# A change to a kernel

A Trainium2 kernel in raw Bass. Each change is traced through the code before it is run; then its result is given, and at the end why.

## The inputs

From the reference program:

~~~python
kernel_name = 'mk_adaln_attn_ffn_d2_seqx_r8_6e4ce1'
~~~

The reference program's inputs, by name, type and shape:

~~~text
x: float32 [8, 256, 128]
cond_1024: float32 [8, 128]
L0_cond_WQ_w: float32 [128, 1024]
L0_cond_WQ_b: float32 [1024]
L0_cond_WK_w: float32 [128, 1024]
L0_cond_WK_b: float32 [1024]
L0_cond_WV_w: float32 [128, 1024]
L0_cond_WV_b: float32 [1024]
L0_cond_WO_w: float32 [1024, 128]
L0_cond_WO_b: float32 [128]
L0_attn_Wqkv: float32 [128, 3072]
L0_attn_Wout: float32 [1024, 128]
L0_attn_bout: float32 [128]
L0_cond2_W_ir: float32 [128, 128]
L0_cond2_W_iz: float32 [128, 128]
L0_cond2_W_in: float32 [128, 128]
L0_cond2_b_ir: float32 [128]
L0_cond2_b_iz: float32 [128]
L0_cond2_b_in: float32 [128]
L0_cond2_W_hr: float32 [128, 128]
L0_cond2_W_hz: float32 [128, 128]
L0_cond2_W_hn: float32 [128, 128]
L0_cond2_b_hn: float32 [128]
L0_ffn_router_w: float32 [8, 128]
L0_ffn_W1: float32 [8, 128, 512]
L0_ffn_b1: float32 [8, 512]
L0_ffn_W2: float32 [8, 512, 128]
L0_ffn_b2: float32 [8, 128]
L1_cond_W: float32 [128, 256]
L1_cond_b: float32 [128]
L1_cond_alpha: float32 [128]
L1_attn_w_q12: float32 [128, 256]
L1_attn_w_k12: float32 [128, 256]
L1_attn_w_v: float32 [128, 128]
L1_attn_lambda_q1: float32 [128]
L1_attn_lambda_k1: float32 [128]
L1_attn_lambda_q2: float32 [128]
L1_attn_lambda_k2: float32 [128]
L1_cond2_weight: float32 [128, 128]
L1_ffn_gate_w: float32 [8, 128]
L1_ffn_wg: float32 [8, 512, 128]
L1_ffn_wu: float32 [8, 512, 128]
L1_ffn_wd: float32 [8, 128, 512]
~~~

## The kernel

This version passes the check below. Parts that the changes do not touch are left out, as marked.

~~~python
from contextlib import ExitStack
import concourse.bass as bass
from concourse import mybir
F32 = mybir.dt.float32
BF16 = mybir.dt.bfloat16
I32 = mybir.dt.int32
ACT = mybir.ActivationFunctionType
ALU = mybir.AluOpType
AX = mybir.AxisListType
P = 128
B, T, D = 8, 256, 128
TOK = B * T
NBLK = TOK // P
HEADS, HD = 16, 64
INNER = HEADS * HD
NC = INNER // P
E = 8
FF = 512
NF = FF // P
CAPACITY = -(-TOK * 5 // (E * 4))
ROWS = {}
# ... lines 22 to 30 left out
def allocate(nc, ctx):
    n = Net()
    def sb(name, shape, dt=F32):
        return ctx.enter_context(nc.sbuf_tensor(name, shape, dt))
    n.sb = sb
    n.xT = sb("xT", [P, TOK])
    n.cols = sb("cols", [P, P])
    n.ident = sb("ident", [P, P])
    n.identb = sb("identb", [P, P], BF16)
    n.gru_w = sb("gru_w", [P, 6, P])
# ... lines 41 to 56 left out
    n.load_experts = ctx.enter_context(nc.semaphore("load_experts"))
# ... lines 58 to 60 left out
def setup(nc, n, a, wq, wk, wv, wo):
# ... lines 62 to 65 left out
    with ExitStack() as local:
        def sem(name):
            return local.enter_context(nc.semaphore(name))
# ... lines 69 to 74 left out
        with nc.Block() as block:
            @block.sync
            def _(sp):
                for name, src in small:
                    r0, k = ROWS[name]
                    sp.dma_start(rows[r0:r0 + k, :], src.rearrange("(r d) -> r d", d=P)).then_inc(n.load_small, 16)
                r0, k = ROWS["b1"]
                sp.dma_start(rows[r0:r0 + k, :], a["L0_ffn_b1"].rearrange("e (c f) -> (e c) f", f=P)).then_inc(n.load_small, 16)
                for name, src in (("cond", "cond_1024"), ("router", "L0_ffn_router_w"), ("gate", "L1_ffn_gate_w")):
                    r0, k = ROWS[name]
                    sp.dma_start(rows[r0:r0 + k, :], a[src]).then_inc(n.load_small, 16)
                r0 = ROWS["b2_0"][0]
# ... lines 87 to 123 left out
def local_attention(nc, n, a, yB, wq, wk, wv, wo, wqkv, wout):
    J = 3
    GB = 2
    W = GB * T
    NG = B // GB
    STEPS = NG * NC
    LAG = NC + 2
    NK = LAG + 2
    R = 32
    HR = HEADS
    SCALE = float(HD) ** -0.5
    with ExitStack() as local:
        def sb(name, shape, dt=F32):
            return local.enter_context(nc.sbuf_tensor(name, shape, dt))
        def ps(name, shape, dt=F32):
            return local.enter_context(nc.psum_tensor(name, shape, dt))
        def sem(name):
            return local.enter_context(nc.semaphore(name))
# ... lines 142 to 168 left out
        y_ps = ps("y_ps", [P, W])
# ... lines 170 to 183 left out
        with nc.Block() as block:
# ... lines 185 to 209 left out
            def _(pe):
# ... lines 211 to 258 left out
                def scores(s, j):
# ... lines 260 to 266 left out
                    at = R * (j + 1)
# ... lines 268 to 369 left out
            def _(act):
# ... lines 371 to 423 left out
                for s in range(STEPS + LAG + 1):
                    after, at = divmod(s, NC)
# ... lines 426 to 439 left out
            def _(dve):
# ... lines 441 to 460 left out
                for dst, src, scale in ((akZ, akT, SCALE), (avZ, avT, 1.0)):
                    for h in range(2):
                        at = slice(HD * h, HD * h + HD)
# ... lines 464 to 506 left out
                def soft_scale(g):
                    dve.wait_ge(soft, 9 * g + 4)
                    if g >= 1:
                        dve.wait_ge(turned, g)
# ... lines 511 to 517 left out
                def part_rest(g):
                    dve.wait_ge(soft, 9 * g + 6)
                    nc.vector.tensor_tensor(rest1[:, :, :], rows, parts[:, :, 0, :], ALU.subtract).then_inc(soft, 1)
# ... lines 521 to 523 left out
                def part_last(g):
                    dve.wait_ge(soft, 9 * g + 8)
                    nc.vector.tensor_tensor(rest2[:, :, :], rest1[:, :, :], parts[:, :, 1, :], ALU.subtract).then_inc(soft, 1)
# ... lines 527 to 546 left out
                for s in range(STEPS + LAG + 1):
                    u = s - LAG
                    after, at = divmod(s, NC)
# ... lines 550 to 580 left out
def linear_attention(nc, n, yB, wqkv, wout):
    SEG = T // P
# ... lines 583 to 585 left out
    W = P + 2
    GROUPS = ((0, 1, 2), (3, 4, 5), (6, 7))
    NG = len(GROUPS)
    with ExitStack() as local:
        def sb(name, shape, dt=F32):
            return local.enter_context(nc.sbuf_tensor(name, shape, dt))
        def ps(name, shape):
            return local.enter_context(nc.psum_tensor(name, shape, F32))
        def sem(name):
            return local.enter_context(nc.semaphore(name))
# ... lines 596 to 614 left out
        turned = sem("l_turned"); turned_kept = sem("l_turned_kept"); out_done = sem("l_out"); added = sem("l_added")
# ... lines 616 to 624 left out
        with nc.Block() as block:
            @block.tensor
            def _(pe):
                pe.wait_ge(n.load_linear, 32)
                def project(b, i):
# ... lines 630 to 640 left out
                    else:
                        at = T * b + P * (j // 2)
# ... lines 643 to 646 left out
                def key_values(b, j):
# ... lines 648 to 650 left out
                    for k, c in enumerate(GROUPS[j]):
                        for i in range(SEG):
                            mm = nc.tensor.matmul(kv_ps[g % 2][:, k, :], kk[b % 2][:, i, P * c:P * c + P],
                                                  vv[b % 2][:, i, c, :], start=(i == 0), stop=(i == SEG - 1))
                    mm.then_inc(kv_done, 1)
                def attend(b, j):
                    i, grp = divmod(j, NG)
                    g = 2 * NG * b + j
                    pe.wait_ge(kv_kept, NG * b + grp + 1)
                    if g >= 2:
                        pe.wait_ge(normed, g - 1)
                    for k, c in enumerate(GROUPS[grp]):
# ... lines 663 to 665 left out
                def turn(b, j):
                    i, half = divmod(j, 2)
                    pe.wait_ge(normed, 2 * NG * b + NG * i + (2, 3)[half])
                    if 4 * b + j >= 1:
                        pe.wait_ge(turned_kept, 4 * b + j)
                    for k in range(4):
                        c = 4 * half + k
                        mm = nc.tensor.transpose(t_ps[:, k, :], heads[:, i, P * c:P * c + P], n.ident[:, :])
                    mm.then_inc(turned, 1)
# ... lines 675 to 708 left out
            def _(act):
                act.wait_ge(const, 1)
                def keep(b, i):
                    if b >= B:
                        return
                    g = PIECES * b + i
                    act.wait_ge(proj_done, g + 1)
                    if i >= ELU:
                        j = i - ELU
                        if b >= 2:
                            act.wait_ge(kv_done, NG * (b - 1))
                        out = vv[b % 2][:, j // 2, 4 * (j % 2):4 * (j % 2) + 4, 0:P]
                        nc.scalar.activation(out, pj[g % 2][:, :].rearrange("p (c f) -> p c f", f=P), ACT.Copy).then_inc(piece_kept, 1)
                        act.wait_ge(piece_kept, g + 1)
                        act.sem_inc(v_kept, 1)
                        return
                    e = ELU * b + i
                    if e >= 2:
                        act.wait_ge(elu_done, e - 1)
                    nc.scalar.activation(ex[e % 2][:, :], pj[g % 2][:, :], ACT.Exp).then_inc(elu_in, 1)
                    nc.scalar.activation(rl[e % 2][:, :], pj[g % 2][:, :], ACT.Relu).then_inc(elu_in, 1)
                    act.wait_ge(elu_in, 2 * (e + 1))
                    act.sem_inc(piece_kept, 1)
                def keep_turned(b, j):
                    i, half = divmod(j, 2)
                    act.wait_ge(turned, 4 * b + j + 1)
                    if b >= 1 and j == 0:
                        act.wait_ge(out_done, b)
                    nc.scalar.activation(headsT[:, 4 * half:4 * half + 4, P * i:P * i + P], t_ps[:, :, :],
                                         ACT.Copy).then_inc(turned_kept, 1)
                for i in range(PIECES):
                    keep(0, i)
                for b in range(B):
                    for i in range(6):
                        keep(b + 1, i)
                    keep_turned(b, 0)
                    keep(b + 1, 6)
                    keep_turned(b, 1)
                    keep(b + 1, 7)
                    keep(b + 1, 8)
                    keep_turned(b, 2)
                    keep(b + 1, 9)
                    keep_turned(b, 3)
                    keep(b + 1, 10)
                    keep(b + 1, 11)
            @block.vector
            def _(dve):
# ... lines 756 to 774 left out
                def keep_key_values(b, j):
                    g, k = NG * b + j, len(GROUPS[j])
                    c = GROUPS[j][0]
# ... lines 778 to 782 left out
                def normalise(b, j):
                    i, grp = divmod(j, NG)
                    g, k, c = 2 * NG * b + j, len(GROUPS[grp]), GROUPS[grp][0]
                    dve.wait_ge(att_done, g + 1)
                    if b >= 1 and j == 0:
                        dve.wait_ge(turned, 4 * b)
# ... lines 789 to 795 left out
                                            ALU.mult).then_inc(normed, 1)
                def add(b):
                    dve.wait_ge(out_done, b + 1)
                    bout = ROWS["bout"][0]
                    x = n.xT[:, :].rearrange("p (t b) -> p b t", b=B)[:, b]
                    nc.vector.scalar_tensor_tensor(x, out_ps[:, :], n.cols[:, bout:bout + 1], n.xB[:, T * b:T * b + T],
                                                   ALU.add, ALU.add).then_inc(added, 1)
                for e in range(ELU):
                    elu(0, e)
                for b in range(B):
                    keep_key_values(b, 0)
                    elu(b + 1, 0)
                    keep_key_values(b, 1)
                    elu(b + 1, 1)
                    keep_key_values(b, 2)
                    for e in range(2, ELU):
                        elu(b + 1, e)
                        normalise(b, e - 2)
                    add(b)
def gru_scan(nc, n, a, hist, w1, w2, diffT, logits):
    G = P // B
    GROUPS = T // G
    JOBS = GROUPS * E
    SEG = T // P
    FILL = 16
    b10, b20, r0 = ROWS["b1"][0], ROWS["b2_0"][0], ROWS["router"][0]
    with ExitStack() as local:
        def sb(name, shape, dt=F32):
            return local.enter_context(nc.sbuf_tensor(name, shape, dt))
        def sem(name):
            return local.enter_context(nc.semaphore(name))
        def ps(name, shape):
            return local.enter_context(nc.psum_tensor(name, shape, F32))
# ... lines 829 to 840 stand in the diff
        top, mark, first_e, choice = sb("g_top", [P, 1]), sb("g_mark", [P, E]), sb("g_first", [P, 1]), sb("g_choice", [P, E])
# ... lines 842 to 848 stand in the diff
        choice_kept = sem("g_choice_kept"); bias_in = sem("g_bias_in"); bias_kept = sem("g_bias_kept"); back_in = sem("g_back_in"); kept = sem("g_kept")
        def gate_slot(pre, s):
            return pre[s // G % 2][:, B * (s % G):B * (s % G) + B]
        def n_slot(s):
            return pre_n[s // G % 2][:, 16 * (s % G):16 * (s % G) + 16]
        def second(ap):
            return ap.rearrange("p (b two) -> p two b", two=2)[:, 1]
        def first(ap):
            return ap.rearrange("p (b two) -> p two b", two=2)[:, 0]
        def at_step(s):
# ... lines 859 to 867 stand in the diff
                sp.dma_start(w1[:, :, :], a["L0_ffn_W1"].rearrange("e d f -> d e f")).then_inc(n.load_experts, 16)
                sp.dma_start(w2[:, :, :, :], a["L0_ffn_W2"].rearrange("e (f p) d -> p e f d", p=P)).then_inc(n.load_experts, 16)
            @block.gpsimd
            def _(pool):
                pool.memset(hist[:, 16 * 40:], 0.0).then_inc(hist_zero, 1)
            @block.tensor
            def _(pe):
                pe.wait_ge(n.load_later, n.later_loads)
                pe.wait_ge(const, 4)
                def inputs(g, i):
                    if g >= 2 and i == 0:
                        pe.wait_ge(state, G * (g - 1) + 1)
                    nv = pre_n[g % 2][:, 0:256].rearrange("p (x two) -> p two x", two=2)
                    rv, zv = pre_r[g % 2][:, 0:P], pre_z[g % 2][:, 0:P]
                    out = (rv, zv, nv[:, 1], nv[:, 0], rv, zv, nv[:, 1])[i]
                    if i < 3:
                        lhsT, rhs = n.gru_w[:, i, :], n.xT[:, P * g:P * g + P]
# ... lines 885 to 963 stand in the diff
            @block.scalar
            def _(act):
                act.preload_act_table(ACT.Sigmoid)
                act.wait_ge(const, 4)
# ... lines 968 to 994 stand in the diff
                V.tensor_scalar(zero_hot[:, :], n.iota8[:, :], 0.0, None, ALU.is_equal).then_inc(const, 1)
                V.memset(hist[:, 0:16 * 40], 0.0).then_inc(const, 1)
                dve.wait_ge(const, 4)
                V.tensor_copy(second(at_step(0)), n.condT).then_inc(state, 1)
                dve.wait_ge(state, 1)
                def choose(g, k):
                    dve.wait_ge(logits_in, g + 1)
# ... lines 1002 to 1010 stand in the diff
                        if g:
                            dve.wait_ge(choice_in, g)
                            dve.wait_ge(summed, E * g)
                        ins = V.scalar_tensor_tensor(choice[:, :], iota_m8[:, :], first_e[:, 0:1], zero_hot[:, :],
                                                     ALU.is_equal, ALU.subtract)
                    ins.then_inc(choosing, 1)
                def add(v):
                    g, e = divmod(v, E)
                    dve.wait_ge(y_in, v + 1)
                    if e == 0:
                        if g:
                            dve.wait_ge(back_in, g)
                        V.tensor_copy(y0[:, :], y_ps)
                        dve.wait_ge(choosing, 4 * (g + 1))
                        V.tensor_scalar(diff[:, :], y_ps, choice[:, 0:1], None, ALU.mult).then_inc(summed, 1)
                    else:
                        dve.wait_ge(summed, v)
                        V.scalar_tensor_tensor(diff[:, :], y_ps, choice[:, e:e + 1], diff[:, :],
                                               ALU.mult, ALU.add).then_inc(summed, 1)
                def keep(g):
                    cols = slice(P * g, P * g + P)
                    dve.wait_ge(back_in, g + 1)
                    V.scalar_tensor_tensor(n.xT[:, cols], turn_ps, n.cols[:, b20:b20 + 1], n.xT[:, cols],
# ... lines 1034 to 1075 stand in the diff
    with ExitStack() as local:
        def sb(name, shape, dt=F32):
            return local.enter_context(nc.sbuf_tensor(name, shape, dt))
        def sem(name):
            return local.enter_context(nc.semaphore(name))
        wide = [P, NBLK, E]
        score, prob, mark, chosen = (sb(k, wide) for k in ("r_score", "r_prob", "r_mark", "r_chosen"))
        top, total, best, first = (sb(k, [P, NBLK]) for k in ("r_top", "r_total", "r_best", "r_first"))
        mine, rest1, rest2 = (sb(k, wide) for k in ("r_mine", "r_rest1", "r_rest2"))
        parts = sb("r_parts", [P, NBLK, 3, E], BF16)
        picks = sb("r_picks", [P, NBLK, 3, E], BF16)
        partsT = sb("r_partsT", [3 * E, TOK], BF16)
        picksT = sb("r_picksT", [3 * E, TOK], BF16)
        iota_m8 = sb("iota_m8", [P, E])
        before = sb("before", [P, P])
        ones = sb("r_ones", [P, P], BF16)
        gt = [sb(f"r_gt{i}", [P, 1024], BF16) for i in range(3)]
        tied = sb("r_tied", [P, P], BF16)
        zeros = sb("r_zeros", [P, NBLK], BF16)
        cum = [sb(f"r_cum{i}", [P, NBLK * E]) for i in range(2)]
        counts = sb("r_counts", [P, 3, NBLK])
        rank, kept = sb("r_rank", [P, NBLK]), sb("r_kept", [P, NBLK])
        diag = sb("r_diag", [P, NBLK, P], BF16)
        added = [sb(f"r_added{i}", [P, 2 * T]) for i in range(4)]
        const = sem("r_const"); step = sem("r_step")
        exp_done = sem("r_exp"); turned = sem("r_turned"); turned_kept = sem("r_turned_kept")
        row_in = sem("row_in"); counted = sem("counted"); final = sem("r_final")
        diag_done = sem("r_diag_done"); spread = sem("r_spread"); totals_in = sem("r_totals"); totals_kept = sem("r_totals_kept"); adding = sem("r_adding"); summed = sem("r_summed"); added_in = sem("r_added_in");
        with ExitStack() as early:
            tp = early.enter_context(nc.psum_tensor("tp", [3 * E, TOK], BF16))
            tq = early.enter_context(nc.psum_tensor("tq", [3 * E, TOK], BF16))
            with nc.Block() as block:
                @block.gpsimd
                def _(pool):
                    pool.memset(before[:, :], 1.0).then_inc(const, 1)
                    pool.tensor_scalar(iota_m8[:, :], n.iota8[:, :], -float(E), None, ALU.add).then_inc(const, 1)
# ... lines 1112 to 1117 left out
                def _(act):
# ... lines 1119 to 1121 left out
                    act.wait_ge(turned, 2)
                    nc.scalar.activation(partsT[:, :], tp[:, :], ACT.Copy).then_inc(turned_kept, 1)
                @block.tensor
                def _(pe):
                    for src, dst, ready in ((picks, tq, 6), (parts, tp, 14)):
                        pe.wait_ge(step, ready)
                        for i in range(NBLK):
                            mm = nc.tensor.transpose(dst[:, P * i:P * i + P],
                                                     src[:, i, :, :].rearrange("p k e -> p (k e)"), n.identb[:, :])
                        mm.then_inc(turned, 1)
                @block.vector
                def _(dve):
                    at = [0]
                    def done(ins):
                        at[0] += 1
                        ins.then_inc(step, 1)
                        dve.wait_ge(step, at[0])
# ... lines 1139 to 1142 left out
                    done(V.tensor_reduce(top[:, :], logits[:, :, :], AX.X, ALU.max))
                    done(V.tensor_tensor(score[:, :, :], logits[:, :, :], per_token(top), ALU.subtract))
                    dve.wait_ge(const, 3)
                    ramp = iota_m8[:, :].unsqueeze(1).broadcast_to(wide)
                    done(V.scalar_tensor_tensor(mark[:, :, :], score[:, :, :], 0.0, ramp, ALU.is_equal, ALU.mult))
                    done(V.tensor_reduce(first[:, :], mark[:, :, :], AX.X, ALU.min))
                    done(V.tensor_tensor(chosen[:, :, :], ramp, per_token(first), ALU.is_equal))
                    done(V.tensor_copy(picks[:, :, :, :], chosen[:, :, :].unsqueeze(2).broadcast_to([P, NBLK, 3, E])))
                    dve.wait_ge(exp_done, 1)
                    done(V.tensor_reduce(total[:, :], prob[:, :, :], AX.X, ALU.add))
# ... lines 1153 to 1155 left out
                    done(V.tensor_tensor(rest1[:, :, :], mine[:, :, :], parts[:, :, 0, :], ALU.subtract))
                    done(V.tensor_copy(parts[:, :, 1, :], rest1[:, :, :]))
                    done(V.tensor_tensor(rest2[:, :, :], rest1[:, :, :], parts[:, :, 1, :], ALU.subtract))
                    done(V.tensor_copy(parts[:, :, 2, :], rest2[:, :, :]))
                    dve.wait_ge(turned, 1)
# ... lines 1161 to 1164 left out
        with ExitStack() as middle:
# ... lines 1166 to 1168 left out
            with nc.Block() as block:
                @block.tensor
                def _(pe):
                    def fill(r):
# ... lines 1173 to 1175 left out
                        for at in range(0, w, 512):
                            mm = nc.tensor.matmul(rows[r % 3][:, at:min(at + 512, w)], picksT[:, P * i:P * i + P],
                                                  partsT[:, c0 + at:c0 + min(at + 512, w)], start=True, stop=True)
# ... lines 1179 to 1184 left out
                    nc.tensor.matmul(later, ones[:, :], zeros[:, :], start=True, stop=False, skip_group_check=True)
                    for r in range(NP):
                        i, c0, w, _ = pieces[r]
                        pe.wait_ge(counted, r + 1)
                        for m in range(c0 // P, (c0 + w) // P):
                            if m > i:
                                nc.tensor.matmul(later[:, m:m + 1], gt[r % 3][:, P * m - c0:P * m - c0 + P], ones[:, 0:1],
                                                 start=False, stop=True, skip_group_check=True)
                        nc.tensor.matmul(later[:, 0:1], ones[:, :], zeros[:, 0:1], start=False, stop=True,
                                         skip_group_check=True).then_inc(summed, 1)
# ... lines 1195 to 1216 left out
                def _(dve):
                    V = nc.vector
                    for r in range(NP):
# ... lines 1220 to 1222 left out
                        if r >= 3:
                            dve.wait_ge(summed, r - 2)
                        if k == 0:
                            if i:
                                dve.wait_ge(final, i)
                            V.scalar_tensor_tensor(tied[:, :], rows[r % 3][:, 0:P], p, before[:, :],
                                                   ALU.is_equal, ALU.mult, accum_out=counts[:, 2, i:i + 1]).then_inc(final, 1)
# ... lines 1230 to 1232 left out
                    V.tensor_reduce(kept[:, :], cum[1][:, :].rearrange("p (i e) -> p i e", e=E), AX.X, ALU.add).then_inc(final, 1)
                    dve.wait_ge(counted, NP)
                    dve.wait_ge(final, NBLK + 1)
                    V.tensor_reduce(rank[:, :], counts[:, :, :].rearrange("p k i -> p i k"), AX.X, ALU.add).then_inc(final, 1)
                    dve.wait_ge(final, NBLK + 2)
                    V.tensor_tensor(rank[:, :], rank[:, :], kept[:, :], ALU.add).then_inc(final, 1)
                    dve.wait_ge(final, NBLK + 3)
                    dve.wait_ge(summed, NP)
                    V.tensor_tensor(rank[:, :], rank[:, :], later, ALU.subtract).then_inc(final, 1)
                    dve.wait_ge(final, NBLK + 4)
                    V.tensor_scalar(kept[:, :], rank[:, :], float(CAPACITY), None, ALU.is_lt).then_inc(final, 1)
                    dve.wait_ge(final, NBLK + 5)
                    for m in range(4):
                        blocks = slice(4 * m, 4 * m + 4)
                        V.tensor_tensor(diag[:, blocks, :], n.identb[:, :].unsqueeze(1).broadcast_to([P, 4, P]),
                                        kept[:, blocks].unsqueeze(2).broadcast_to([P, 4, P]), ALU.mult).then_inc(diag_done, 1)
# ... lines 1249 to 1275 left out
def gate_scan(nc, n, a, s2, qk, vt, wgT, wuT, wdT):
    G = 32
# ... lines 1278 to 1283 left out
    SPAN = 32
    plan, at = {}, 0
    for p in range(T // SPAN - 1):
        at = max(at, SPAN * (p + 1))
# ... lines 1288 to 1293 left out
    with ExitStack() as local:
        def sb(name, shape, dt=F32):
            return local.enter_context(nc.sbuf_tensor(name, shape, dt))
        def sem(name):
            return local.enter_context(nc.semaphore(name))
# ... lines 1299 to 1304 left out
        pre = [local.enter_context(nc.psum_tensor(f"s_pre{i}", [P, 512], F32)) for i in range(2)]
# ... lines 1306 to 1313 left out
        turned = sem("s_turned"); w_kept = sem("w_kept"); const = sem("s_const"); z_in = sem("z_in")
        pre_in = sem("s_pre_in"); gate_done = sem("s_gate"); leaked = sem("leaked")
        arg_done = sem("s_arg"); state = sem("s_state")
        def second(ap):
            return ap.rearrange("p (b two) -> p two b", two=2)[:, 1]
        with nc.Block() as block:
# ... lines 1320 to 1335 left out
            def _(pe):
                for i in range(2):
                    mm = nc.tensor.transpose(w_ps[:, i, :], n.l1w[:, D * i:D * i + D], n.ident[:, :])
                mm.then_inc(turned, 1)
                pe.wait_ge(w_kept, 1)
                pe.wait_ge(const, 2)
                def inputs(g):
                    if g >= 2:
                        pe.wait_ge(state, G * (g - 1) + 1)
                    w = B * G
                    nc.tensor.matmul(pre[g % 2][:, 0:w], wT[:, 1, :], n.xT[:, w * g:w * g + w], start=True, stop=False,
                                     skip_group_check=True)
                    nc.tensor.matmul(pre[g % 2][:, 0:w], n.b_l1[:, :], ones_w[:, :], start=False, stop=False,
                                     skip_group_check=True)
                inputs(0)
                for s in range(T):
                    pe.wait_ge(state, s + 1)
                    at = 8 * (s % G)
                    nc.tensor.matmul(pre[s // G % 2][:, at:at + B], wT[:, 0, :], s2[:, 8 * s:8 * s + B],
                                     start=False, stop=True, skip_group_check=True).then_inc(pre_in, 1)
# ... lines 1356 to 1367 left out
                    if s in plan:
# ... lines 1369 to 1376 left out
                        else:
                            for j in range(2):
                                states = s2[:, B:B + B * P].rearrange("p (t b) -> p b t", b=B)[:, 2 * k + j]
# ... lines 1380 to 1385 left out
            def _(act):
                act.wait_ge(turned, 1)
# ... lines 1388 to 1390 left out
                for s in range(T):
                    act.wait_ge(pre_in, s + 1)
                    nc.scalar.activation(second(gates[s % 2][:, :]), pre[s // G % 2][:, 8 * (s % G):8 * (s % G) + 8],
                                         ACT.Sigmoid).then_inc(gate_done, 1)
                    act.wait_ge(arg_done, s + 1)
                    nc.scalar.activation(s2[:, 8 * s + 8:8 * s + 16], second(targ[s % 2][:, :]), ACT.Tanh).then_inc(state, 1)
# ... lines 1397 to 1432 left out
def diff_attention(nc, n, s2, qk, vt):
    SPAN = 32
# ... lines 1435 to 1437 left out
    SEG = T // P
    UNITS = B * SEG
    with ExitStack() as local:
        def sb(name, shape, dt=F32):
            return local.enter_context(nc.sbuf_tensor(name, shape, dt))
        def ps(name, shape):
            return local.enter_context(nc.psum_tensor(name, shape, F32))
        def sem(name):
            return local.enter_context(nc.semaphore(name))
# ... lines 1447 to 1451 left out
        diff = [sb(f"diff{i}", [P, T]) for i in range(2)]
        diffT = [sb(f"diffT{i}", [P, SEG, P]) for i in range(2)]
# ... lines 1454 to 1456 left out
        ys2, w2, dsum, mod_eps = sb("ys2", [P, B]), sb("w2", [P, D]), sb("dsum", [P, B]), sb("m_eps", [P, 1])
# ... lines 1458 to 1467 left out
        with nc.Block() as block:
# ... lines 1469 to 1476 left out
            def _(pe):
                pe.wait_ge(pre, 1)
                for i, row in enumerate(("lk1", "lk2")):
                    r0 = ROWS[row][0]
# ... lines 1481 to 1484 left out
                for g in range(6):
                    if g >= 2:
                        pe.wait_ge(pj_kept, g - 1)
                    for i in range(2):
# ... lines 1489 to 1492 left out
                        else:
                            states = s2[:, B * (P + 1):B * (T + 1)].rearrange("p (t b) -> p b t", b=B)[:, 2 * (g - 2) + i]
# ... lines 1495 to 1540 left out
            def _(act):
# ... lines 1542 to 1563 left out
                def keep(u):
                    act.wait_ge(t_in, u + 1)
                    if u >= 2:
                        act.wait_ge(o_in, u - 1)
                    nc.scalar.activation(diffT[u % 2][:, :, :], t_ps[u % 2][:, :, :], ACT.Copy).then_inc(t_kept, 1)
# ... lines 1569 to 1588 left out
            def _(dve):
                V = nc.vector
                for i, row in enumerate(("lq1", "lq2")):
                    r0 = ROWS[row][0]
# ... lines 1593 to 1620 left out
                def keep(u):
                    dve.wait_ge(o_in, u + 1)
                    V.tensor_copy(heads[:, u, :], o_ps[u % 2][:, :]).then_inc(o_kept, 1)
# ... lines 1624 to 1643 left out
def sparse_experts(nc, n, mB, mrow, yrow, wgT, wuT, wdT, out):
# ... lines 1645 to 1653 left out
    with ExitStack() as local:
        def sb(name, shape, dt=F32):
            return local.enter_context(nc.sbuf_tensor(name, shape, dt))
        def ps(name, shape, dt=F32):
            return local.enter_context(nc.psum_tensor(name, shape, dt))
        def sem(name):
            return local.enter_context(nc.semaphore(name))
# ... lines 1661 to 1663 left out
        y0, y1 = sb("y_top", [P, NBLK, D]), sb("y_next", [P, NBLK, D])
        val, mark, one, two, both = (sb(k, wide) for k in ("m_val", "m_mark", "m_one", "m_two", "m_both"))
        v1, v2, first, gap, p_exp, p_sum, p_top, p_next = (sb(k, [P, NBLK]) for k in (
            "m_v1", "m_v2", "m_first", "m_gap", "m_exp", "m_sum", "m_ptop", "m_pnext"))
        iota_m8 = sb("m_iota", [P, E])
# ... lines 1669 to 1687 left out
        hid = [sb(f"x_hid{i}", [P, FF]) for i in range(2)]
# ... lines 1689 to 1693 left out
        y_ps = bank_a[:, 0, :]
# ... lines 1695 to 1700 left out
        logits_in = sem("x_logits"); step = sem("x_step"); gap_in = sem("x_gap"); exp_done = sem("x_exp")
# ... lines 1702 to 1710 left out
        with nc.Block() as block:
            @block.tensor
            def _(pe):
# ... lines 1714 to 1755 left out
                def hidden(j):
                    if j >= SLOTS:
                        return
                    e = pe.value_load(owner_i[0:1, j:j + 1], min_val=0, max_val=E - 1)
                    at[j] = e
                    pe.wait_ge(x_kept, j + 1)
                    if j >= 2:
                        pe.wait_ge(hid_done, j - 1)
                    for k, wT in enumerate((wgT, wuT)):
                        nc.tensor.matmul(gu[2 * (j % 2) + k][:, :], xT[j % 3][:, :],
                                         wT[:, bass.ds(e, 1), :].rearrange("p e f -> p (e f)"),
                                         start=True, stop=True).then_inc(gu_in, 1)
# ... lines 1768 to 1783 left out
                at = {}
# ... lines 1785 to 1841 left out
            def _(dve):
                V = nc.vector
                at = [0]
# ... lines 1845 to 1851 left out
                for g in range(4):
                    cols = slice(512 * g, 512 * g + 512)
# ... lines 1854 to 2033 left out
def program(nc, a, out):
    with ExitStack() as ctx:
# ... lines 2036 to 2048 left out
            w1 = mid.enter_context(nc.sbuf_tensor("w1", [P, E, FF], F32))
            w2 = mid.enter_context(nc.sbuf_tensor("w2e", [P, E, NF, D], F32))
            hist = mid.enter_context(nc.sbuf_tensor("hist", [P, 16 * (T + P // B)], F32))
            diffT = mid.enter_context(nc.sbuf_tensor("expert_diff", [P, TOK], F32))
            logits = mid.enter_context(nc.sbuf_tensor("logits", [P, NBLK, E], F32))
# ... lines 2054 to 2058 left out
        with ExitStack() as mid:
            s2 = mid.enter_context(nc.sbuf_tensor("s2", [P, TOK + P], F32))
# ... lines 2061 to 2081 left out
~~~

## The check

Each version is built for the chip and then run in the instruction-level simulator with its race detector on. The run must end, and the outputs must be finite and agree with the reference within bounds. A version can fail by a data race, a semaphore race, a deadlock, NaN or inf, wrong values, a read of memory that it has not written, or a refusal by the build. The simulator fills memory that was never written with NaN and refuses most reads of bytes that still belong to an earlier tile.

## Change 1, to the kernel above

~~~diff
--- before.py
+++ after.py
@@ -829,12 +829,13 @@
         pre_r = [ps(f"pre_r{i}", [P, 512]) for i in range(2)]
         pre_z = [ps(f"pre_z{i}", [P, 512]) for i in range(2)]
         pre_n = [ps(f"pre_n{i}", [P, 512]) for i in range(2)]
-        h_ps = ps("gh_ps", [P, NF, P])
-        y_bank = ps("gy_ps", [P, 4, P])
-        y_ps, turn_ps, diff_ps, logits_ps = (y_bank[:, i, :] for i in range(4))
-        rz = [sb(f"rz{i}", [P, 32]) for i in range(2)]
+        h_bank = ps("gh_ps", [P, 4, P])
+        h_ps, turn_ps, diff_ps = h_bank[:, 0:2, :], h_bank[:, 2, :], h_bank[:, 3, :]
+        logits_ps = turn_ps[:, 0:E]
+        y_ps = ps("gy_ps", [P, 512])[:, 0:P]
+        reset = [sb(f"reset{i}", [P, 16]) for i in range(2)]
         narg = [sb(f"narg{i}", [P, 16]) for i in range(2)]
-        keepz = [sb(f"keepz{i}", [P, 16]) for i in range(2)]
+        fresh = [sb(f"fresh{i}", [P, 16]) for i in range(2)]
         mix = [sb(f"mix{i}", [P, 16]) for i in range(2)]
         hid = [sb(f"ghid{i}", [P, NF, P]) for i in range(2)]
         diff, y0 = sb("g_diff", [P, D]), sb("g_y0", [P, D])
@@ -842,7 +843,7 @@
         choiceT = sb("g_choiceT", [E, P])
         iota_m8, zero_hot = sb("g_iota", [P, E]), sb("g_zero_hot", [P, E])
         const = sem("g_const"); r_pre = sem("r_pre"); z_pre = sem("z_pre"); n_pre = sem("n_pre")
-        r_done = sem("r_done"); z_done = sem("z_done"); narg_done = sem("narg_done"); n_done = sem("n_done"); z_used = sem("z_used")
+        r_done = sem("r_done"); z_done = sem("z_done"); narg_done = sem("narg_done"); n_done = sem("n_done"); mixed = sem("mixed")
         state = sem("state"); hist_zero = sem("hist_zero"); all_logits = sem("all_logits")
         h_in = sem("g_h_in"); h_done = sem("g_h_done"); y_in = sem("g_y_in"); summed = sem("g_summed")
         logits_in = sem("g_logits"); choosing = sem("g_choosing"); choice_in = sem("g_choice_in")
@@ -859,9 +860,8 @@
             return hist[:, 16 * s:16 * s + 16]
         def tokens(g):
             return second(hist[:, 16 * (G * g + 1):16 * (G * (g + 1) + 1)])
-        def jobs_at(s):
-            return divmod(s - G, G)
-        STEPS = T + G + 5
+        HALVES = 2 * JOBS
+        STEPS = T + G + 2
         with nc.Block() as block:
             @block.sync
             def _(sp):
@@ -885,79 +885,72 @@
                     else:
                         lhsT, rhs = n.gru_b[:, i - 3, :], n.ones_row[:, :]
                     nc.tensor.matmul(out, lhsT, rhs, start=(i < 3), stop=False, skip_group_check=True)
-                def hidden(v):
-                    g, e = divmod(v, E)
-                    if v:
-                        pe.wait_ge(h_done, NF * v)
-                    for f in range(NF):
-                        mm = nc.tensor.matmul(h_ps[:, f, :], w1[:, e, P * f:P * f + P], tokens(g), start=True, stop=True)
+                def hidden(u):
+                    v, half = divmod(u, 2)
+                    grp, e = divmod(v, E)
+                    if u == 0:
+                        pe.wait_ge(n.load_experts, 32)
+                    else:
+                        pe.wait_ge(h_done, 2 * u)
+                    for f in (2 * half, 2 * half + 1):
+                        mm = nc.tensor.matmul(h_ps[:, f % 2, :], w1[:, e, P * f:P * f + P], tokens(grp), start=True, stop=True)
                     mm.then_inc(h_in, 1)
-                def output(v):
-                    g, e = divmod(v, E)
-                    pe.wait_ge(h_done, NF * (v + 1))
-                    if v:
+                def output(u):
+                    v, half = divmod(u, 2)
+                    e = v % E
+                    pe.wait_ge(h_done, 2 * (u + 1))
+                    if half == 0 and v:
                         pe.wait_ge(summed, v)
-                    for f in range(NF):
+                    for f in (2 * half, 2 * half + 1):
                         mm = nc.tensor.matmul(y_ps, hid[v % 2][:, f, :], w2[:, e, f, :], start=(f == 0), stop=(f == NF - 1))
-                    mm.then_inc(y_in, 1)
+                    if half:
+                        mm.then_inc(y_in, 1)
                 def work(s):
-                    g, k = jobs_at(s)
-                    if g < 0:
+                    if s < G:
                         for _ in range(FILL):
                             nc.tensor.matmul(y_ps, n.identb[:, :], n.identb[:, :], start=True, stop=True)
                         return
-                    v = (s - G) // 2
-                    if k % 2 == 0 and v < JOBS:
-                        if v == 0:
-                            pe.wait_ge(n.load_experts, 32)
-                        hidden(v)
-                    if s == G + 3:
-                        pe.wait_ge(choosing, 2)
-                    if k % 2 == 1 and 0 <= v - 1 < JOBS:
-                        output(v - 1)
-                    if k == 1 and g < GROUPS:
-                        if g:
-                            pe.wait_ge(bias_kept, g)
-                        nc.tensor.matmul(logits_ps, tokens(g), n.cols[:, :], start=True, stop=True).then_inc(logits_in, 1)
-                    if k == 3 and g:
-                        pe.wait_ge(summed, E * g)
-                        if g < GROUPS:
-                            pe.wait_ge(choosing, 4 * g + 2)
+                    grp, k = divmod(s - G, G)
+                    if s - G < HALVES:
+                        hidden(s - G)
+                    if k == 0 and grp < GROUPS:
+                        nc.tensor.matmul(logits_ps, tokens(grp), n.cols[:, r0:r0 + E], start=True, stop=True).then_inc(logits_in, 1)
+                    if k == 1 and grp:
+                        pe.wait_ge(summed, E * grp)
                         nc.tensor.transpose(diff_ps, diff[:, :], n.ident[:, :])
                         nc.tensor.transpose(turn_ps, y0[:, :], n.ident[:, :]).then_inc(back_in, 1)
-                    if k == 5 and g < GROUPS:
-                        pe.wait_ge(choosing, 4 * (g + 1))
-                        if g:
-                            pe.wait_ge(kept, 2 * g)
+                    if k == 3 and grp < GROUPS:
+                        pe.wait_ge(choosing, 4 * (grp + 1))
                         nc.tensor.transpose(turn_ps[0:E, :], choice[:, :], n.ident[:, :]).then_inc(choice_in, 1)
-                    if k == 7 and g < GROUPS:
-                        pe.wait_ge(choice_kept, g + 1)
+                    if k == 5 and grp < GROUPS:
+                        pe.wait_ge(choice_kept, grp + 1)
                         nc.tensor.matmul(turn_ps, n.b2[:, :], choiceT[:, :], start=True, stop=True).then_inc(bias_in, 1)
+                    if 0 <= s - G - 1 < HALVES:
+                        output(s - G - 1)
                 for i in range(7):
                     inputs(0, i)
                 for s in range(STEPS):
                     if s < T:
                         h = second(hist[:, 16 * s:16 * (s + G)]).rearrange("p (s b) -> p s b", b=B)
-                        at = 16 * (s % G)
                         at8 = B * (s % G)
-                        r_out, z_out = (pre[s // G % 2][:, at8:at8 + P].rearrange("p (s b) -> p s b", b=B) for pre in (pre_r, pre_z))
-                        n_out = first(pre_n[s // G % 2][:, at:at + 16 * G]).rearrange("p (s b) -> p s b", b=B)
+                        z_out = pre_z[s // G % 2][:, at8:at8 + P].rearrange("p (s b) -> p s b", b=B)
+                        now = second(at_step(s))
                         if s == 24:
                             pe.wait_ge(hist_zero, 1)
                         pe.wait_ge(state, s + 1)
-                        for out, i, ready in ((r_out, 3, r_pre), (n_out, 5, n_pre), (z_out, 4, z_pre)):
-                            nc.tensor.matmul(out, n.gru_w[:, i, :], h, start=False, stop=True,
+                        for out, i, rhs, ready in ((gate_slot(pre_r, s), 3, now, r_pre), (first(n_slot(s)), 5, now, n_pre),
+                                                   (z_out, 4, h, z_pre)):
+                            nc.tensor.matmul(out, n.gru_w[:, i, :], rhs, start=False, stop=True,
                                              skip_group_check=True).then_inc(ready, 1)
                     elif s == T:
                         pe.wait_ge(state, T + 1)
+                        for m in range(NBLK):
+                            b, half = divmod(m, SEG)
+                            states = hist[:, 16:16 * (T + 1)].rearrange("p (t b two) -> p two b t", b=B, two=2)[:, 1]
+                            mm = nc.tensor.matmul(pre_r[0][:, E * m:E * m + E], states[:, b, P * half:P * half + P],
+                                                  n.cols[:, r0:r0 + E], start=True, stop=True)
+                        mm.then_inc(all_logits, 1)
                     work(s)
-                    if T < s <= T + NBLK:
-                        b, half = divmod(s - T - 1, SEG)
-                        states = hist[:, 16:16 * (T + 1)].rearrange("p (t b two) -> p two b t", b=B, two=2)[:, 1]
-                        mm = nc.tensor.matmul(pre_r[0][:, E * (s - T - 1):E * (s - T)], states[:, b, P * half:P * half + P],
-                                              n.cols[:, r0:r0 + E], start=True, stop=True)
-                        if s == T + NBLK:
-                            mm.then_inc(all_logits, 1)
                     g, i = s // G + 1, s % G - 9
                     if g < GROUPS and 0 <= i < 7:
                         inputs(g, i)
@@ -968,27 +961,37 @@
                 for s in range(STEPS):
                     if s < T:
                         act.wait_ge(r_pre, s + 1)
-                        nc.scalar.activation(second(rz[s % 2][:, 0:16]), gate_slot(pre_r, s), ACT.Sigmoid).then_inc(r_done, 1)
+                        nc.scalar.activation(second(reset[s % 2][:, :]), gate_slot(pre_r, s), ACT.Sigmoid).then_inc(r_done, 1)
                         act.wait_ge(z_pre, s + 1)
-                        nc.scalar.activation(second(rz[s % 2][:, 16:32]), gate_slot(pre_z, s), ACT.Sigmoid).then_inc(z_done, 1)
+                        nc.scalar.activation(second(fresh[s % 2][:, :]), gate_slot(pre_z, s), ACT.Sigmoid, scale=-1.0).then_inc(z_done, 1)
                         act.wait_ge(narg_done, s + 1)
-                        nc.scalar.activation(first(mix[s % 2][:, :]), second(narg[s % 2][:, :]), ACT.Tanh).then_inc(n_done, 1)
-                    v, odd = divmod(s - G, 2)
-                    if odd and 0 <= v < JOBS:
+                        nc.scalar.activation(first(mix[s % 2][:, :]), second(narg[s % 2][:, :]), ACT.Tanh, scale=-1.0).then_inc(n_done, 1)
+                    u = s - G
+                    if 0 <= u < HALVES:
+                        v, half = divmod(u, 2)
                         e = v % E
-                        act.wait_ge(h_in, v + 1)
+                        act.wait_ge(h_in, u + 1)
+                        grp, k = divmod(u, G)
+                        if k == 0:
+                            act.wait_ge(choosing, 4 * grp + 2)
+                        if k == 1 and grp:
+                            act.wait_ge(kept, 2 * grp)
+                        if k == 3:
+                            act.wait_ge(choice_kept, grp + 1)
+                        if k == 5:
+                            act.wait_ge(bias_kept, grp + 1)
                         if v >= 2:
                             act.wait_ge(y_in, v - 1)
-                        for f in range(NF):
+                        for f in (2 * half, 2 * half + 1):
                             at = b10 + NF * e + f
-                            nc.scalar.activation(hid[v % 2][:, f, :], h_ps[:, f, :], ACT.Relu,
+                            nc.scalar.activation(hid[v % 2][:, f, :], h_ps[:, f % 2, :], ACT.Relu,
                                                  bias=n.cols[:, at:at + 1]).then_inc(h_done, 1)
             @block.vector
             def _(dve):
                 V = nc.vector
                 for i in range(2):
-                    V.memset(rz[i][:, :], 0.0)
-                    V.memset(keepz[i][:, :], 0.0)
+                    V.memset(reset[i][:, :], 0.0)
+                    V.memset(fresh[i][:, :], 0.0)
                     last = V.memset(mix[i][:, :], 0.0)
                 last.then_inc(const, 1)
                 V.tensor_scalar(iota_m8[:, :], n.iota8[:, :], -float(E), None, ALU.add).then_inc(const, 1)
@@ -1002,9 +1005,9 @@
                     if g or k:
                         dve.wait_ge(choosing, 4 * g + k)
                     if k == 0:
-                        ins = V.tensor_reduce(top[:, :], logits_ps[:, r0:r0 + E], AX.X, ALU.max)
+                        ins = V.tensor_reduce(top[:, :], logits_ps, AX.X, ALU.max)
                     elif k == 1:
-                        ins = V.scalar_tensor_tensor(mark[:, :], logits_ps[:, r0:r0 + E], top[:, 0:1], iota_m8[:, :], ALU.is_equal, ALU.mult)
+                        ins = V.scalar_tensor_tensor(mark[:, :], logits_ps, top[:, 0:1], iota_m8[:, :], ALU.is_equal, ALU.mult)
                     elif k == 2:
                         ins = V.tensor_reduce(first_e[:, :], mark[:, :], AX.X, ALU.min)
                     else:
@@ -1034,42 +1037,46 @@
                                            ALU.add, ALU.add).then_inc(kept, 1)
                     dve.wait_ge(bias_kept, g + 1)
                     V.tensor_tensor(diffT[:, cols], diff_ps, diffT[:, cols], ALU.add).then_inc(kept, 1)
+                def turned(s):
+                    grp, k = divmod(s - G, G)
+                    if k == 0 and grp < GROUPS:
+                        choose(grp, 0)
+                        choose(grp, 1)
+                    if k == 1 and grp:
+                        keep(grp - 1)
+                    if k == 3 and grp < GROUPS:
+                        dve.wait_ge(choice_in, grp + 1)
+                        V.tensor_copy(choiceT[:, :], turn_ps[0:E, :]).then_inc(choice_kept, 1)
+                    if k == 5 and grp < GROUPS:
+                        dve.wait_ge(bias_in, grp + 1)
+                        V.tensor_copy(diffT[:, P * grp:P * grp + P], turn_ps).then_inc(bias_kept, 1)
                 for s in range(STEPS):
                     if s < T:
                         p = s % 2
                         dve.wait_ge(r_done, s + 1)
                         dve.wait_ge(n_pre, s + 1)
-                        V.tensor_tensor_scan(narg[p][:, :], rz[p][:, 0:16], n_slot(s), 0.0,
+                        V.tensor_tensor_scan(narg[p][:, :], reset[p][:, :], n_slot(s), 0.0,
                                              ALU.mult, ALU.add).then_inc(narg_done, 1)
-                        z = second(rz[p][:, 16:32])
                         dve.wait_ge(z_done, s + 1)
-                        V.tensor_scalar(second(keepz[p][:, :]), z, -1.0, 1.0, ALU.mult, ALU.add).then_inc(z_used, 1)
-                        V.tensor_tensor(second(mix[p][:, :]), z, second(at_step(s)), ALU.mult).then_inc(z_used, 1)
-                        dve.wait_ge(z_used, 2 * s + 2)
+                        V.scalar_tensor_tensor(second(mix[p][:, :]), second(fresh[p][:, :]), 1.0, second(at_step(s)),
+                                               ALU.subtract, ALU.mult).then_inc(mixed, 1)
+                    if s >= G:
+                        turned(s)
+                    if s < T:
+                        dve.wait_ge(mixed, s + 1)
                         dve.wait_ge(n_done, s + 1)
-                        V.tensor_tensor_scan(at_step(s + 1), keepz[p][:, :], mix[p][:, :], 0.0,
-                                             ALU.mult, ALU.add).then_inc(state, 1)
-                    g, k = jobs_at(s)
-                    if g < 0:
+                        V.tensor_tensor_scan(at_step(s + 1), fresh[p][:, :], mix[p][:, :], 0.0,
+                                             ALU.mult, ALU.subtract).then_inc(state, 1)
+                    if s < G:
                         continue
-                    if k == 4 and g:
-                        keep(g - 1)
-                    if k == 2 and g < GROUPS:
-                        choose(g, 0)
-                        choose(g, 1)
-                    if k == 3 and g < GROUPS:
-                        choose(g, 2)
-                        choose(g, 3)
-                    if k == 6 and g < GROUPS:
-                        dve.wait_ge(choice_in, g + 1)
-                        V.tensor_copy(choiceT[:, :], turn_ps[0:E, :]).then_inc(choice_kept, 1)
-                    if k == 8 and g < GROUPS:
-                        dve.wait_ge(bias_in, g + 1)
-                        V.tensor_copy(diffT[:, P * g:P * g + P], turn_ps).then_inc(bias_kept, 1)
-                    v = (s - G) // 2 - 2
+                    grp, k = divmod(s - G, G)
+                    if k == 1 and grp < GROUPS:
+                        choose(grp, 2)
+                        choose(grp, 3)
+                    v = (s - G) // 2 - 1
                     if k % 2 == 0 and 0 <= v < JOBS:
                         add(v)
-                    if s == T + NBLK + 1:
+                    if s == T + 1:
                         dve.wait_ge(all_logits, 1)
                         V.tensor_copy(logits[:, :, :].rearrange("p i e -> p (i e)"), pre_r[0][:, 0:NBLK * E])
 def route_top1(nc, n, logits, diffT):
~~~

### Trace

1. The hunks in order:
- PSUM and SBUF: `h_bank` [P,4,P] now holds `h_ps` (2 slots), `turn_ps`, `diff_ps` and `logits_ps = turn_ps[:, 0:E]`. `y_ps` gets bank `gy_ps` alone. `rz` and `keepz` become `reset` and `fresh`.
- Semaphores: `mixed` replaces `z_used`.
- Schedule: `HALVES = 256`, `STEPS = 274`; `jobs_at` goes.
- PE: half jobs `hidden(u)` and `output(u)`; new places for logits, transposes and bias; r and n matmuls of 8 columns; z still wide; all final logits at `s == T`.
- ACT: negated sigmoid and tanh; per-half relu with waits on `choosing`, `kept`, `choice_kept`, `bias_kept`.
- DVE: memsets, narrow logits reads, `turned(s)`, new gate arithmetic, moved `choose` and `add`.

2. Space and names. Each [P,512] fp32 tensor is 2 KiB, so six `pre_*`, `gh_ps` and `gy_ps` make 8 banks, as before. SBUF shrinks slightly. G = 16, GROUPS = 16, JOBS = 128. All users of `rz`, `keepz`, `z_used` and `jobs_at` are replaced in the diff.

3. Arithmetic. Does the sign bookkeeping hold? `fresh` odd elements are sigmoid(-x) = 1-z, and even elements stay 0 from the memset. `mix` even is tanh(-a) = -n; `mix` odd is (fresh-1)*h = -z*h. The scan gives first 0*state-(-n) = n, then (1-z)*n + z*h, which is the old update. The `narg` scan is unchanged apart from the name of its first operand. All operands of the new `scalar_tensor_tensor` are SBUF, starting at partition 0, with an immediate scalar.

4. Gate matmuls. r and n now read `now` and write only slot s. The old wide form added products of zero history to later slots, so narrowing loses nothing. z still reads `hist` s..s+15; at s=0 that is below step 40, zeroed by DVE under `const`, and s=24 waits `hist_zero`. At s=255 it reads up to step 270 of 272.
Can DVE write `at_step(s+1)` while z reads it? DVE passes `dve.wait_ge(z_done, s + 1)`, which follows `z_pre`, incremented by that very matmul. The order holds.

5. Double buffers. `fresh[p]` at step s is overwritten by ACT after `z_pre` s+1, hence after `state` s+1, which follows the scan of step s-1 and so that of s-2. `mix[p]` even is written after `narg_done`; odd is written by DVE, and the scan waits `mixed` s+1 and `n_done` s+1. `narg[p]` at s follows `n_done` s-1, waited for in step s-2. Same-engine read after write from `mix` to scan has its semaphore, as the Trainium skill's VectorE page requires. `at_step(s)` is read by DVE after `r_done` s+1, which itself depends on `state` s+1.

6. The shared bank at k=0, first trip s=16, u=0. PE waits `load_experts` 32, writes two h slots, incs `h_in` to 1, then the logits matmul incs `logits_in` to 1. ACT has `h_in` but must wait `choosing` 2. DVE runs `choose(0,0)` and `choose(0,1)` in `turned(16)`, then ACT reads. PE's next write into the bank is `hidden(1)`, waiting `h_done` 2. The Trainium skill's PSUM page says two engines on one bank and quadrant collide even for two reads; here PE, DVE and ACT take strict turns.

7. k=1. For grp=0 no transpose happens, and `if k == 1 and grp` skips the ACT wait to match. For grp=1 (s=33, u=17): `hidden(17)` waits `h_done` 34; PE waits `summed` 8, transposes diff and y0, incs `back_in` to 1. DVE `keep(0)` reads both and brings `kept` to 2; ACT waits `kept` 2 before touching the bank. `summed` 8 comes from `add(7)` at s=32, end of the DVE step, with `y_in` 8 from `output(15)` in PE step 32, needing `h_done` 32 from ACT step 31. No cycle arises.

8. k=3 and k=5. PE waits `choosing` 4 for group 0 (done by DVE at k=1), transposes choice; DVE copies and incs `choice_kept`; ACT waits it at k=3. At k=5 PE waits `choice_kept`, writes bias; DVE copies; ACT waits `bias_kept`. The removed PE waits on `kept` and `bias_kept` need a substitute: `hidden(u)` waits `h_done` 2u, and those ACT incs follow `kept` at k=1 and `bias_kept` at k=5. That closes both, including the next group's logits overwriting `turn_ps`.

9. Do the `start=True` clears spoil anything sharing a bank? Everything in `h_bank` is a single-matmul result, and the clear touches bits only. The one accumulation spread over two steps, y over f=0..3, has its own bank. During s<16 the fill matmuls use it, finished in order before `output(0)`.

10. y traffic. `output(2v)` waits `summed` v, so `add(v-1)` has read. `add(v)` sits at s = 16+2v+2 and waits `y_in` v+1, from `output(2v+1)` in the same PE step; nothing ahead of it in PE needs that add. `hid[v%2]` is rewritten by ACT only after `y_in` v-1, i.e. job v-2 read. `add(8g)` at k=2 waits `back_in` g (k=1) and `choosing` 4(g+1) (k=1). `choose(g,3)` waits `choice_in` g and `summed` 8g, both already reachable.

11. Could `turned(s)` before the state scan deadlock? DVE at s waits for PE work of s, which sits behind `state` s+1 (already given) and `h_done` 2u from ACT step s-1. ACT step s-1 needs only DVE's `turned(s-1)`, which precedes its scan. ACT's tanh of s precedes its job waits. It progresses.

12. Tokens. For group g at s = 16(g+1), the last token column is `at_step(16(g+1))`, written when `state` reaches s+1, which PE has waited for.

13. Tail. s=256: PE waits `state` 257 and writes `pre_r[0]` columns 0..127; group 15 uses `pre_r[1]`, and group 14's sigmoid reads of `pre_r[0]` precede the waited state. DVE copies at s=257 after `all_logits` 1. s=271: u=255 is the last relu, `h_done` 512. s=272: `output(255)`, `add(127)`, `summed` 128. s=273: k=1, grp=16, PE transposes after `h_done` 512 and `summed` 128; `keep(15)` waits `back_in` 16 and `bias_kept` 16. 274 steps cover exactly this.

14. Weighing. No fault was met. The riskiest access is DVE's read of `turn_ps`/`logits_ps` in the bank ACT reads for h; it is closed by ACT's four per-k waits, with `pe.wait_ge(h_done, 2 * u)` passing the order back to PE. The remaining doubt is builder acceptance of subtract in the scan and slicing of the aliases. The forecast is a pass.

Verdict before the run: it passes the check (chance of passing: 88 in 100).

### Result

The version passed the check. It also gave the right result on a Trainium2 chip.

## Why change 1 passed

A near version failed with a data race:

~~~text
PsumBankConflict: PSUM bank conflict (core 0): Activation READ(pre_rn0) and the earlier PE WRITE(pre_rn0) both use PSUM bank 0, partitions 0-31, and nothing orders them: the earlier instruction is PE instruction #1066 and engine Activation is only synchronized with PE instructions through #1065.
Prior Instruction I-3763 :  PE Matmult out=[dt.float32@pre_rn0_set:[[512, 128], [2, 8]]] in=[dt.float32@hist_set+1:[[4352, 128], [2, 8]], dt.float32@gru_w_set+640:[[768, 128], [1, 128]]] start_tensor_calc=False stop_tensor_calc=True tile_size=(128, 128) tile_position=(0, 0)  update:S[n_pre]++1
[cut]
~~~

From that version to this one (the hunks that bear on the fault; 12 others are left out):

~~~diff
--- before.py
+++ after.py
@@ -827,13 +827,11 @@
         def ps(name, shape):
             return local.enter_context(nc.psum_tensor(name, shape, F32))
-        pre_rn = [ps(f"pre_rn{i}", [P, 512]) for i in range(2)]
+        pre_r = [ps(f"pre_r{i}", [P, 512]) for i in range(2)]
         pre_z = [ps(f"pre_z{i}", [P, 512]) for i in range(2)]
-        pre_n = [bank[:, 0:256] for bank in pre_rn]
-        pre_r = [bank[:, 256:256 + P] for bank in pre_rn]
-        h_ps = ps("gh_ps", [P, NF, P])
-        y_bank = [ps(f"gy_ps{i}", [P, 4, P]) for i in range(2)]
-        y_ps = [bank[:, 0, :] for bank in y_bank]
-        turn_bank = ps("g_turn", [P, 4, P])
-        turn_ps, diff_ps, logits_ps, final_ps = (turn_bank[:, i, :] for i in range(4))
+        pre_n = [ps(f"pre_n{i}", [P, 512]) for i in range(2)]
+        h_bank = ps("gh_ps", [P, 4, P])
+        h_ps, turn_ps, diff_ps = h_bank[:, 0:2, :], h_bank[:, 2, :], h_bank[:, 3, :]
+        logits_ps = turn_ps[:, 0:E]
+        y_ps = ps("gy_ps", [P, 512])[:, 0:P]
         reset = [sb(f"reset{i}", [P, 16]) for i in range(2)]
         narg = [sb(f"narg{i}", [P, 16]) for i in range(2)]
@@ -881,5 +879,5 @@
                         pe.wait_ge(state, G * (g - 1) + 1)
                     nv = pre_n[g % 2][:, 0:256].rearrange("p (x two) -> p two x", two=2)
-                    rv, zv = pre_r[g % 2], pre_z[g % 2][:, 0:P]
+                    rv, zv = pre_r[g % 2][:, 0:P], pre_z[g % 2][:, 0:P]
                     out = (rv, zv, nv[:, 1], nv[:, 0], rv, zv, nv[:, 1])[i]
                     if i < 3:
@@ -887,5 +885,5 @@
                     else:
                         lhsT, rhs = n.gru_b[:, i - 3, :], n.ones_row[:, :]
-                    nc.tensor.matmul(out, lhsT, rhs, start=(i < 2), stop=False, skip_group_check=True)
+                    nc.tensor.matmul(out, lhsT, rhs, start=(i < 3), stop=False, skip_group_check=True)
                 def hidden(u):
                     v, half = divmod(u, 2)
~~~

The tightest place is the start of each step. PE issues the r matmul and then the n matmul with no wait between them, while ACT passes `act.wait_ge(r_pre, s + 1)` and reads `gate_slot(pre_r, s)`. Nothing orders that read against the n write. It is harmless only because `pre_r` and `pre_n` are separate [P, 512] banks, declared in lines the change keeps.

In the near version both were slices of `pre_rn`: n in columns 0:256, r in 256:384. Its message names an Activation READ of `pre_rn0` against PE #1066. That matmul reads `gru_w_set+640` (index 5, since 5 * 128 = 640) and increments `n_pre`; ACT was synchronized only through #1065, likely the r matmul. The columns were disjoint, but the PSUM page's rule is bank × quadrant, and the message applies it. The split also explains `start=(i < 3)`: `pre_n` needs its own first clear.

The two extra banks come from packing h, turn and diff into `h_bank` and using one `y_ps`. That sharing is held by ACT's waits on `choosing`, `kept`, `choice_kept` and `bias_kept`, and by `pe.wait_ge(h_done, 2 * u)`, which carries the order back to PE.

The trace in hindsight. The forecast was right. Steps 6 to 8 decided it, tracing the shared `h_bank` through each k.

The gap is the r/n pair. Step 2 counts six `pre_*` banks and step 4 says r and n "write only slot s", but no step asks whether ACT's r read can meet PE's n write in one bank. The separate declarations close it.

Step 11 is false in "ACT step s-1 needs only DVE's `turned(s-1)`": ACT also waits `r_pre`, `z_pre`, `narg_done`, `h_in` and, from v = 2, `y_in`. These all come from earlier work, so its conclusion stands. Step 9 is too narrow in calling y "the one accumulation spread over two steps": the gate sums in `pre_r`, `pre_z` and `pre_n` also start in `inputs` and end in later steps. They stand in banks of their own, where no clear comes between, so its conclusion stands too.

The run settles step 14's doubt about subtract in the scan and the sliced aliases. No step rested on left-out lines.

To carry over. When PSUM tensors are regrouped into banks, list for every read the next write its producer engine issues without a wait, and check that it lands in another bank or quadrant, or that the reader's own waits cover it too; disjoint columns do not separate them. Where a bank is shared, find the wait that orders each pair of engines.
